# A change to a kernel

A Trainium2 kernel in Tile. Each change is traced through the code before it is run; then its result is given, and at the end why.

## The inputs

From the reference program:

~~~python
kernel_name = 'mk_gnn_ffn_d4_gnn_r16_bab3b4'
~~~

The reference program's inputs, by name, type and shape:

~~~text
x: float32 [625, 512]
src: int32 [20000]
dst: int32 [20000]
edge_attr_4: float32 [20000, 4]
edge_attr_8: float32 [20000, 8]
L0_gnn_W1: float32 [512, 512]
L0_gnn_b1: float32 [512]
L0_gnn_W2: float32 [512, 512]
L0_gnn_b2: float32 [512]
L0_ffn_Ws: float32 [512, 8]
L0_ffn_bs: float32 [8]
L0_ffn_W1: float32 [8, 512, 128]
L0_ffn_b1: float32 [8, 128]
L0_ffn_W2: float32 [8, 128, 512]
L0_ffn_b2: float32 [8, 512]
L1_gnn_W_up0: float32 [128, 128]
L1_gnn_W_up1: float32 [128, 128]
L1_gnn_W_mlp1: float32 [8, 64]
L1_gnn_W_mlp2: float32 [64, 64]
L1_gnn_W_mlp3: float32 [64, 64]
L1_gnn_W_mlp4: float32 [64, 512]
L1_gnn_W_out0: float32 [256, 128]
L1_gnn_W_out1: float32 [256, 128]
L1_ffn_W1: float32 [128, 512]
L1_ffn_b1: float32 [128]
L1_ffn_W2: float32 [128, 128]
L1_ffn_b2: float32 [128]
L1_ffn_W3: float32 [512, 128]
L1_ffn_b3: float32 [512]
L2_gnn_W: float32 [512, 1024]
L2_gnn_b: float32 [512]
L2_ffn_W_ih: float32 [4, 2048, 512]
L2_ffn_W_hh: float32 [4, 2048, 512]
L2_ffn_b_ih: float32 [4, 2048]
L2_ffn_b_hh: float32 [4, 2048]
L2_ffn_W_sel: float32 [4, 1536]
L2_ffn_b_sel: float32 [4]
L3_gnn_W_l: float32 [512, 512]
L3_gnn_b_l: float32 [512]
L3_gnn_W_r: float32 [512, 512]
L3_gnn_gamma: float32 [512]
L3_gnn_beta: float32 [512]
L3_ffn_w_q: float32 [512, 512]
L3_ffn_keys: float32 [8, 256, 2, 32]
L3_ffn_weight_down_embed: float32 [4096, 512]
L3_ffn_weight_up_embed: float32 [4096, 512]
~~~

## The kernel

This version passes the check below. Parts that the changes do not touch are left out, as marked.

~~~python
import math
from contextlib import ExitStack
import concourse.bass as bass
import concourse.tile as tile
from concourse import mybir
from concourse.bass import ds
from concourse.masks import make_identity
from concourse._compat import with_exitstack
F32 = mybir.dt.float32
BF16 = mybir.dt.bfloat16
F16 = mybir.dt.float16
I32 = mybir.dt.int32
# ... lines 13 to 15 left out
AX = mybir.AxisListType
PSUM = bass.MemoryType.PSUM
DRAM = bass.MemoryType.DRAM
PE = mybir.EngineType.PE
DVE = mybir.EngineType.DVE
N = 625
D = 512
P = 125
NT = N // P
# ... lines 25 to 32 left out
IGFO = [0, 2, 1, 3]
@with_exitstack
def kernel_body(ctx: ExitStack, tc: tile.TileContext, a: dict, out: bass.AP):
# ... lines 36 to 52 left out
    src_i = keep.tile([P, EJ], I32, name="src_i")
# ... lines 54 to 88 left out
    with tc.tile_pool(name="w0", bufs=1) as w0:
# ... lines 90 to 109 left out
        with tc.tile_pool(name="ab1", bufs=1) as ab1, tc.tile_pool(name="ab", bufs=4) as ab:
            dst_i = ab1.tile([P, EJ], I32, name="dst_i")
# ... lines 112 to 118 left out
            for o, w in HALVES:
                with tc.tile_pool(name="abps", bufs=1, space=PSUM) as abps:
                    acc = [abps.tile([P, w], F32, name=f"adj{i}") for i in range(NT)]
                    for j in range(EJ):
# ... lines 123 to 127 left out
                        for i in range(NT):
                            nc.tensor.matmul(acc[i], hs[:, tok(i)], hd,
                                             start=(j == 0), stop=(j == EJ - 1))
                    for i in range(NT):
                        nc.any.tensor_copy(adj[:, i, o:o + w], acc[i])
        with tc.tile_pool(name="l0", bufs=1) as l0, tc.tile_pool(name="l0w", bufs=2) as l0w, \
                tc.tile_pool(name="l0ps", bufs=2, space=PSUM) as psum:
            pc = psum.tile([P, NT], F32, name="cnt")
# ... lines 136 to 149 left out
            for i, (w, b) in enumerate(gw):
                aggregated(psum, nT, n)
                for t in range(NT):
                    ps = psum.tile([P, D], F32, name="mm")
# ... lines 154 to 162 left out
            for t in range(NT):
                nc.vector.tensor_tensor(adj[:, t, tok(t)], adj[:, t, tok(t)], ident[:P, :P],
                                        ALU.subtract)
                ps = psum.tile([P, P], F32, name="mm")
                nc.tensor.matmul(ps, icnt[:, t:t + 1].to_broadcast([P, P]), ident[:P, :P],
# ... lines 168 to 177 left out
            for t in range(NT):
                ps = psum.tile([P, 8], F32, name="cnt")
# ... lines 180 to 182 left out
                mx = l0w.tile([P, 1], F32, name="mx")
                nc.vector.tensor_reduce(mx, lg, AX.X, ALU.max, negate=True)
                ex = l0w.tile([P, 8], F32, name="ex")
                nc.scalar.activation(ex, lg, AF.Exp, bias=mx)
                sm = l0w.tile([P, 1], F32, name="sm")
                nc.vector.tensor_reduce(sm, ex, AX.X, ALU.add)
# ... lines 189 to 198 left out
            for e in range(8):
# ... lines 200 to 204 left out
                for t in range(NT):
                    ps = psum.tile([P, D], F32, name="mm")
                    product(ps, [(hT[:, tok(t)], fw2[:, e, :]),
                                 (ident[:8, e:e + 1].to_broadcast([8, P]), fb2)])
# ... lines 209 to 212 left out
    with tc.tile_pool(name="l1", bufs=1) as l1:
# ... lines 214 to 238 left out
        ends = l1.tile([1, 3, NT], I32, name="ends")
        with tc.tile_pool(name="l1u", bufs=1) as l1u, tc.tile_pool(name="l1uw", bufs=2) as l1uw, \
                tc.tile_pool(name="l1ups", bufs=2, space=PSUM) as psum:
# ... lines 242 to 244 left out
            for t in range(NT):
# ... lines 246 to 251 left out
                ps = psum.tile([P, 4, 128], F32, name="mm")
# ... lines 253 to 258 left out
            dg_i = l1u.tile([NG, EG * P], I32, name="dg_i")
            nc.sync.dma_start(dg_i, a["dst"].rearrange("(g e) -> g e", g=NG))
# ... lines 261 to 263 left out
            nc.vector.tensor_reduce(lh[:, 0:1], dg, AX.X, ALU.min)
            nc.vector.tensor_reduce(lh[:, 1:2], dg, AX.X, ALU.max)
# ... lines 266 to 275 left out
            fl = l1u.tile([1, 3, NT], F32, name="fl")
# ... lines 277 to 283 left out
            nc.vector.tensor_reduce(fl[:, 0, :], at_g, AX.X, ALU.min)
            nc.vector.tensor_scalar(fl[:, 0, :], fl[:, 0, :], float(NG), float(NG - 1), ALU.add,
# ... lines 286 to 289 left out
            nc.vector.tensor_reduce(fl[:, 1, :], at_g, AX.X, ALU.max)
            nc.vector.scalar_tensor_tensor(fl[:, 1, :], fl[:, 0, :], 1.0, fl[:, 1, :], ALU.add,
                                           ALU.max)
            nc.vector.tensor_scalar(fl[:, 2, :], fl[:, 0, :], float(2 * P), None, ALU.mult)
            nc.vector.tensor_scalar(fl[:, 0:2, :], fl[:, 0:2, :], float(EG), None, ALU.mult)
            nc.vector.tensor_copy(ends, fl)
        with tc.tile_pool(name="eg", bufs=2) as eg, \
                tc.tile_pool(name="emlp", bufs=4, space=PSUM) as emlp:
# ... lines 298 to 308 left out
        with tc.tile_pool(name="ed", bufs=1) as ed, \
                tc.tile_pool(name="eacc", bufs=1, space=PSUM) as eacc:
            acc = [[eacc.tile([P, 512], F32, name=f"acc{b}{k}") for k in range(2)]
# ... lines 312 to 314 left out
            hot = [ed.tile([P, P], F32, name=f"hot{b}") for b in range(2)]
# ... lines 316 to 320 left out
            who = ed.tile([P, EG], I32, name="who")
# ... lines 322 to 324 left out
            with tc.tile_critical(), ExitStack() as sems:
                te, ac, ve, gp = nc.tensor, nc.scalar, nc.vector, nc.gpsimd
                h3w = h3T.rearrange("p g e -> p (g e)")
                def semaphore(name):
                    return sems.enter_context(nc.semaphore(f"l1_{name}"))
                def take(engine, sem, n):
                    engine.wait_ge(sem, n).then_inc(sem, -n)
                p2d_t, p2d_s, p2a, p2e, e2p, a2p, a2p_h, d2a, d2p, d2d, d2g, g2g, g2d_arm = (semaphore(n) for n in (
                    "p2d_t", "p2d_s", "p2a", "p2e", "e2p", "a2p", "a2p_h", "d2a", "d2p", "d2d", "d2g", "g2g", "g2d_arm"))
                g2d = [semaphore(f"g2d{v}") for v in range(EG)]
                def loop(engine, kind, i):
                    cur, end = regs[kind]
                    engine.reg_load(cur, ends[0:1, 0, i:i + 1])
                    engine.reg_load(end, ends[0:1, 1, i:i + 1])
# ... lines 339 to 344 left out
                for i in range(NT):
                    name, only, cur, end = loop(gp, "g", i)
                    nc.br(name, engines=only)
                    with nc.body(name, valid_engines=only):
                        j = gp.snap(cur, min_val=0, max_val=EJ - EG)
                        for v in range(EG):
                            gp.tensor_copy(who[:, v:v + 1], src_i[:, ds(j + v, 1)]).wait_op(
                                d2g, v + 1, "sem-ge").then_inc(g2g, 1)
                            take(gp, g2g, 1)
# ... lines 354 to 359 left out
                        take(gp, d2g, EG)
                        gp.reg_add(cur, cur, EG)
                        gp.br_lt(cur, end, on_true=name, on_false=f"{name}_done")
                    nc.switch_bb(f"{name}_done")
                for i in range(NT):
                    name, only, cur, end = loop(ve, "d", i)
                    nc.br(name, engines=only)
                    with nc.body(name, valid_engines=only):
                        j = ve.snap(cur, min_val=0, max_val=EJ - EG)
                        for v in range(EG):
# ... lines 370 to 372 left out
                            ve.tensor_scalar(hot[b], nodes[:, tok(i)], dst_f[:, ds(j + v, 1)], None,
                                             ALU.is_equal).wait_op(p2d_s, v + 1, "sem-ge")
                            take(ve, g2d_arm, 1)
# ... lines 376 to 378 left out
                            ve.scalar_tensor_tensor(d2, se[v][:, 2, :], y[2], d1, ALU.mult,
                                                    ALU.add).wait_op(
                                d2d, 3 * v + 1, "sem-ge").then_inc(d2d, 1)
                            ve.tensor_tensor(
                                aw[b], tp[b][:, 0:256].rearrange("p (k v) -> p k v", k=2),
                                se[v][:, 0:1, :].to_broadcast([P, 2, 128]), ALU.mult).wait_op(
                                p2d_t, v + 1, "sem-ge").then_inc(d2a, 1)
                            ve.scalar_tensor_tensor(d3, se[v][:, 3, :], y[3], d2, ALU.mult,
                                                    ALU.add).wait_op(
                                d2d, 3 * v + 2, "sem-ge").then_inc(d2d, 1)
                            ve.scalar_tensor_tensor(
                                msg[b][1][:, 1:4, :],
                                tp[b][:, 256:384].unsqueeze(1).to_broadcast([P, 3, 128]), y[0],
                                se[v][:, 1:4, :], ALU.mult, ALU.mult).then_inc(d2g, 1)
                            ve.tensor_tensor(msg[b][1][:, 0, :], tp[b][:, 384:512], d3,
                                             ALU.mult).wait_op(
                                d2d, 3 * v + 3, "sem-ge").then_inc(d2p, 1)
                        take(ve, p2d_s, EG)
                        take(ve, p2d_t, EG)
                        take(ve, d2d, 3 * EG)
                        ve.reg_add(cur, cur, EG)
                        ve.br_lt(cur, end, on_true=name, on_false=f"{name}_done")
# ... lines 401 to 403 left out
                for i in range(NT):
                    name, only, cur, end = loop(ac, "a", i)
                    ac.reg_load(cg, ends[0:1, 2, i:i + 1])
                    nc.br(name, engines=only)
                    with nc.body(name, valid_engines=only):
                        j = ac.snap(cur, min_val=0, max_val=EJ - EG)
                        for v in range(EG):
# ... lines 411 to 416 left out
                            for m in range(4):
                                last = ac.activation(msg[b][0][:, m, :], aw[b][:, min(m, 1), :],
                                                     AF.Copy, scale=ea4[:, m, ds(j + v, 1)])
                                if m == 0:
                                    last.wait_op(d2a, v + 1, "sem-ge")
                            last.then_inc(a2p, 1)
                        take(ac, p2a, EG)
                        take(ac, d2a, EG)
                        ac.reg_add(cg, cg, 2 * P)
                        ac.reg_add(cur, cur, EG)
                        ac.br_lt(cur, end, on_true=name, on_false=f"{name}_done")
                    nc.switch_bb(f"{name}_done")
                    flat = [ms[k][:, i].rearrange("p m v -> p (m v)") for k in range(2)]
                    take(ac, p2e, 1)
                    ac.copy(flat[0], acc[i % 2][0])
                    ac.activation(flat[1][:, 0:128], acc[i % 2][1][:, 0:128], AF.Copy,
                                  scale=1.0 / math.sqrt(3.0))
                    ac.copy(flat[1][:, 128:512], acc[i % 2][1][:, 128:512]).then_inc(e2p, 1)
                def radial(v):
                    r = slice(64 * (v // 2), 64 * (v // 2) + 64)
                    mm = te.matmul(tp[v % 2], h3g[r, (v % 2) * P:(v % 2 + 1) * P], wm4[r, :],
                                   start=True, stop=True)
                    if v == 0:
                        mm.wait_op(a2p_h, 1, "sem-ge")
                    mm.then_inc(p2d_t, 1)
                def sums(i, v, n):
                    for k in range(2):
                        mm = te.matmul(acc[i % 2][k], hot[v % 2],
                                       msg[v % 2][k].rearrange("p m v -> p (m v)"), start=False,
                                       stop=False)
                        mm.wait_op(d2p if k else a2p, n, "sem-ge").then_inc(p2d_s if k else p2a, 1)
                te.sem_inc(p2d_s, 2)
                te.sem_inc(p2a, 2)
                for i in range(NT):
                    name, only, cur, end = loop(te, "p", i)
                    take(te, e2p, 1)
                    for k in range(2):
                        te.matmul(acc[i % 2][k], zb[:, 0:P], zb, start=True, stop=False)
# ... lines 455 to 458 left out
                    take(te, a2p, EG - 1)
                    take(te, a2p_h, 1)
                    take(te, d2p, EG - 1)
                    te.reg_add(cur, cur, EG)
                    te.br_lt(cur, end, on_true=name, on_false=f"{name}_last")
                    with nc.body(name, valid_engines=only):
# ... lines 465 to 469 left out
                        take(te, a2p, EG)
                        take(te, a2p_h, 1)
                        take(te, d2p, EG)
                        te.reg_add(cur, cur, EG)
                        te.br_lt(cur, end, on_true=name, on_false=f"{name}_last")
                    nc.switch_bb(f"{name}_last")
                    sums(i, EG - 1, 1)
                    take(te, a2p, 1)
                    take(te, d2p, 1)
                    for k in range(2):
                        mm = te.matmul(acc[i % 2][k], zb[:, 0:P], zb, start=False, stop=True)
                    mm.then_inc(p2e, 1)
        with tc.tile_pool(name="l1ow", bufs=2) as l1ow, \
                tc.tile_pool(name="l1ops", bufs=2, space=PSUM) as psum:
            scale = 1.0 / (math.sqrt(256.0) * 10.0)
            for t in range(NT):
# ... lines 486 to 493 left out
                ps = psum.tile([P, 4, 128], F32, name="mm")
# ... lines 495 to 501 left out
    with tc.tile_pool(name="w2", bufs=1) as w2:
        whh = w2.tile([128, 4 * 8192], F32, name="whh")
        steps = N - 1
        dt = 1.0 / steps
        with tc.tile_pool(name="rk", bufs=1) as rk, tc.tile_pool(name="rkw", bufs=3) as rkw:
# ... lines 507 to 515 left out
            for i in range(2):
                nc.sync.dma_start(b12[:, i:i + 1], a[f"L1_ffn_b{i + 1}"].unsqueeze(1))
# ... lines 518 to 520 left out
            nc.sync.dma_start(b3r, a["L1_ffn_b3"].unsqueeze(0))
# ... lines 522 to 528 left out
            with tc.tile_pool(name="rkps0", bufs=1, space=PSUM) as psum:
# ... lines 530 to 547 left out
            for t in vs:
                nc.vector.tensor_copy(t, v.to_broadcast([128, N]))
# ... lines 550 to 552 left out
            cnt = rk.tile([128, 1], F32, name="moved")
            flag = rk.tile([1, 1], I32, name="flag")
            with tc.tile_pool(name="rkps", bufs=1, space=PSUM) as psum:
                p2, p1 = ([psum.tile([128, 512], F32, name=f"{n}{i}") for i in range(3)]
                          for n in ("p2", "p1"))
                pf = psum.tile([1, 1], F32, name="pf")
                with tc.tile_critical(), ExitStack() as sems:
                    te, ac, ve = nc.tensor, nc.scalar, nc.vector
                    three = [PE, mybir.EngineType.Activation, DVE]
                    class Channel:
                        def __init__(self, name, reader):
                            self.sem = sems.enter_context(nc.semaphore(name))
                            self.reader, self.n = reader, 0
                        def mark(self, ins):
                            ins.then_inc(self.sem, 1)
                            self.n += 1
                            return self, self.n
                    def after(ins, token):
                        return ins.wait_op(token[0].sem, token[1], "sem-ge") if token else ins
                    def wait(engine, token):
                        return engine.wait_ge(token[0].sem, token[1])
                    channels = [Channel(f"rk_{n}", r) for n, r in (
                        ("a2p", te), ("p2a", ac), ("p2d", ve), ("d2a", ac), ("a2d", ve),
                        ("d2p", te), ("d2d", ve))]
                    a2p, p2a, p2d, d2a, a2d, d2p, d2d = channels
# ... lines 578 to 582 left out
                    with nc.body("rk_sweep", valid_engines=three):
                        ready = [None] * 3
                        for old, new in ((vs[0], vs[1]), (vs[1], vs[0])):
                            check = old is vs[1]
                            if check:
                                dd = d2d.mark(ve.tensor_tensor(
# ... lines 589 to 592 left out
                            for s in range(4):
                                got = []
                                for ch in chunks:
# ... lines 596 to 600 left out
                                    got.append(a2p.mark(after(g, ready[ch])))
                                got = [p2a.mark(after(te.matmul(
                                    p2[ch][:, 0:cw], w2T, gt[:, at(ch)], start=True, stop=True),
                                    got[ch])) for ch in chunks]
                                got = [(a2p if s < 3 else a2d).mark(after(ac.activation(
                                    ht[s][:, at(ch)], p2[ch][:, 0:cw], AF.Tanh, bias=b12[:, 1:2]),
                                    got[ch])) for ch in chunks]
                                if s < 3:
                                    got = [p2d.mark(after(te.matmul(
                                        p1[ch][:, 0:cw], w13, ht[s][:, at(ch)], start=True,
                                        stop=True), got[ch])) for ch in chunks]
                                    ready = [d2a.mark(after(ve.scalar_tensor_tensor(
# ... lines 613 to 619 left out
                                elif s == 2:
                                    sums = [d2d.mark(after(ve.scalar_tensor_tensor(
                                        st[:, at(ch)], ht[2][:, at(ch)], 2.0, ut[:, at(ch)],
                                        ALU.mult, ALU.add), sums[ch])) for ch in chunks]
                                elif s == 3:
                                    for ch in chunks:
                                        wait(ve, sums[ch])
                                        got[ch] = d2p.mark(after(ve.tensor_tensor(
                                            hs[:, at(ch)], st[:, at(ch)], ht[3][:, at(ch)],
                                            ALU.add), got[ch]))
                                    got = [p2d.mark(after(te.matmul(
                                        p1[ch][:, 0:cw], w13s, hs[:, at(ch)], start=True,
                                        stop=True), got[ch])) for ch in chunks]
                                    for ch in chunks:
                                        t = d2d.mark(after(ve.tensor_tensor_scan(
                                            new[:, at(ch, 1)], c3[:, 1:2].to_broadcast([128, cw]),
# ... lines 636 to 638 left out
                                if check and s == 0:
                                    dd = d2d.mark(after(ve.tensor_tensor(
                                        df, df, df, ALU.mult), dd))
                                elif check and s == 1:
                                    dd = d2p.mark(after(ve.scalar_tensor_tensor(
                                        big, big, 2.0 ** -40, df, ALU.max, ALU.is_lt,
                                        accum_out=cnt), dd))
                                elif check and s == 2:
                                    dd = p2d.mark(after(te.matmul(
                                        pf, cnt, ones[:, 0:1], start=True, stop=True), dd))
                                    dd = d2d.mark(after(ve.tensor_copy(flag, pf), dd))
                        d2p.mark(wait(ve, dd))
                        ready = d2a.mark(wait(ve, dd))
                        for c in channels:
                            c.reader.wait_ge(c.sem, c.n).then_inc(c.sem, -c.n)
                        for e, r in flags.items():
                            e.reg_load(r, flag[0:1, 0:1])
                            e.br_ne(r, 0, on_true="rk_sweep", on_false="rk_done")
                    nc.switch_bb("rk_done")
            with tc.tile_pool(name="rkps2", bufs=2, space=PSUM) as psum:
# ... lines 659 to 669 left out
                for t in range(NT):
                    ps = psum.tile([P, D], F32, name="mm")
# ... lines 672 to 674 left out
        with tc.tile_pool(name="l2", bufs=1) as l2, tc.tile_pool(name="l2w", bufs=2) as l2w, \
                tc.tile_pool(name="l2ps", bufs=2, space=PSUM) as psum:
# ... lines 677 to 679 left out
            nc.sync.dma_start(br, a["L2_gnn_b"].unsqueeze(0))
            for s in range(4):
                nc.sync.dma_start(whh[:, s * 8192:(s + 1) * 8192], a["L2_ffn_W_hhT"][s])
# ... lines 683 to 689 left out
            for t in range(NT):
                ps = psum.tile([P, D], F32, name="mm")
# ... lines 692 to 697 left out
        with tc.tile_pool(name="gxk", bufs=1) as gxk:
            nT = gxk.tile([128, NC, N], F32, name="nT")
            with tc.tile_pool(name="gxn", bufs=1) as gxn, \
                    tc.tile_pool(name="gxps0", bufs=2, space=PSUM) as psum:
# ... lines 702 to 704 left out
            with tc.tile_pool(name="gxw", bufs=2) as gxw, \
                    tc.tile_pool(name="gxps", bufs=3, space=PSUM) as psum:
# ... lines 707 to 722 left out
                for cb in range(16):
# ... lines 724 to 726 left out
                            "(c p) q -> p c q", p=128))
                    go = gxw.tile([128, N, 4], F32, name="go")
                    for b in range(4):
                        col = bi[:, cb * 4 + b:cb * 4 + b + 1]
                        for o, w in HALVES:
                            ps = psum.tile([128, w], F32, name="mm")
                            product(ps, [(wih[:, c, b * 128:(b + 1) * 128], nT[:, c, o:o + w])
                                         for c in range(NC)])
                            if o == 0:
                                nc.vector.tensor_scalar(go[:, o:o + w, b], ps, col, None, ALU.add)
                            else:
                                nc.scalar.activation(go[:, o:o + w, b], ps, AF.Identity, bias=col)
                    nc.scalar.dma_start(gx[:, cb], go)
        M, LC, CH = 8, (N - 1) // 8, 6
        with tc.tile_pool(name="ls", bufs=1) as ls, \
                tc.tile_pool(name="lsps", bufs=1, space=PSUM) as psum:
            xr = ls.tile([128, 8 * LC], F32, name="xr")
            nc.vector.memset(xr, 0.0)
            nc.sync.dma_start(xr[0:M], bass.AP(tensor=xl.tensor, offset=xl.offset + 8,
                                          ap=[[8 * LC, M], [1, 8 * LC]]))
            wsel = ls.tile([128, 8, 8], F32, name="wsel")
            nc.sync.dma_start(wsel, a["L2_ffn_W_selhc"])
            ring = ls.tile([128, 2, 16, M, CH, 4], F32, name="ring")
            seen = ls.tile([128, LC // CH, 2, 4 * M], F32, name="seen")
            cc = ls.tile([128, 8 * M + 1], F32, name="cc")
# ... lines 752 to 764 stand in the diff
            gm = ls.tile([128, 4, 4, 4, M], F32, name="gm")
            g2 = ls.tile([128, 2, 8 * M], F32, name="g2")
            gs = ls.tile([128, 16 * M], F32, name="gs")
            mx = ls.tile([M, 8], F32, name="mx")
            ix = ls.tile([M, 8], U32, name="ix")
            ix_f = ls.tile([M, 1], F32, name="ix_f")
# ... lines 771 to 780 stand in the diff
            nc.vector.memset(big, 0.0)
            moved = ls.tile([128, 1], F32, name="moved")
            nc.vector.memset(moved, 1.0)
            flag = ls.tile([1, 1], I32, name="flag")
            cell = ls.tile([M, 4, M], F32, name="cell")
            nc.gpsimd.iota(cell, pattern=[[1, 4], [0, M]], base=0, channel_multiplier=0,
                           allow_small_or_imprecise_dtypes=True)
# ... lines 788 to 803 stand in the diff
            s3 = [ls.tile([128, 4], F32, name=f"s3{i}") for i in range(3)]
            nc.scalar.activation(s3[0], g0[:, 0, :], AF.Sigmoid)
            nc.scalar.activation(s3[1], g0[:, 1, :], AF.Tanh)
            nc.vector.tensor_tensor(c0, s3[0], s3[1], ALU.mult)
            nc.scalar.activation(s3[1], c0, AF.Tanh)
            nc.scalar.activation(s3[2], g0[:, 3, :], AF.Sigmoid)
            nc.vector.tensor_tensor(h0, s3[1], s3[2], ALU.mult)
            nc.vector.tensor_copy(hall[:, 0, :], h0)
            nc.vector.tensor_copy(cs, c0.unsqueeze(2).to_broadcast([128, 4, M]))
            nc.vector.tensor_copy(h, h0.unsqueeze(2).to_broadcast([128, 4, M]))
            with tc.tile_critical(), ExitStack() as sems:
                def semaphore(name):
                    return sems.enter_context(nc.semaphore(f"ls_{name}"))
                def take(engine, sem, n):
                    engine.wait_ge(sem, n).then_inc(sem, -n)
                p2d, d2a, a2d, d2d, a2p, d2g, g2d, g2g = (semaphore(n) for n in (
                    "p2d", "d2a", "a2d", "d2d", "a2p", "d2g", "g2d", "g2g"))
                d2p_h, d2p_m, d2p_f, d2p_o = (semaphore(f"d2p_{n}") for n in "hmfo")
                p2d_e, d2p_e, d2a_e, d2g_e, d2s_e = (semaphore(f"{n}_e") for n in (
                    "p2d", "d2p", "d2a", "d2g", "d2s"))
                freed, filled, landed, s2d_e = (semaphore(n) for n in (
                    "freed", "filled", "landed", "s2d_e"))
                def back(engine, go_on, half, first, second, end):
                    if half == 0:
                        engine.br_eq(go_on, 0, on_true=end, on_false=second)
                    else:
                        engine.br_ne(go_on, 0, on_true=first, on_false=end)
                te = nc.tensor
# ... lines 832 to 837 stand in the diff
                    for k in ks:
# ... lines 839 to 853 stand in the diff
                        for k in range(4):
                            mm = te.matmul(pl, src[:, k, :], wsel[:, o + k, :], start=False,
                                           stop=(o == 0 and k == 3))
                            if k == 0:
                                mm.wait_op(sem, 1, "sem-ge")
                    mm.then_inc(p2d, 1)
                    te.br_eq(hot_r, 0, on_true="ls_hot0", on_false="ls_go1")
                for c in range(1, 4):
                    with nc.body(f"ls_go{c}", valid_engines=only):
                        te.br_eq(hot_r, c, on_true=f"ls_hot{c}",
# ... lines 864 to 886 stand in the diff
                    nxt = f"ls_if{c + 1}" if c < 3 else "ls_back0"
                    if c:
# ... lines 889 to 896 stand in the diff
                        if c < 3:
                            te.br_eq(hot_r, c, on_true=f"ls_rest{c}", on_false=f"ls_back{c + 1}")
                        else:
                            te.br("ls_rest3")
                with nc.body("ls_next", valid_engines=only):
                    for sem in (d2p_h, d2p_m, d2p_f, d2p_o, a2p):
                        take(te, sem, 1)
                    te.reg_add(at, at, 8)
                    te.reg_add(left, left, -1)
                    te.br_ne(left, 0, on_true="ls_step", on_false="ls_chunk")
                with nc.body("ls_chunk", valid_engines=only):
                    te.matmul(pcnt, moved, ones[:, 0:1], start=True, stop=True).wait_op(
                        d2p_e, 1, "sem-ge").then_inc(p2d_e, 1)
                    te.reg_mov(left, CH)
                    te.reg_load(go_on, flag[0:1, 0:1]).wait_op(d2p_e, 2, "sem-ge")
                    te.reg_load(hot_r, hi[0:1, 0:1])
                    take(te, d2p_e, 2)
                    te.br_eq(go_on, 0, on_true="ls_end", on_false="ls_wrap")
                with nc.body("ls_wrap", valid_engines=only):
                    te.br_lt(at, 8 * LC, on_true="ls_step", on_false="ls_zero")
                with nc.body("ls_zero", valid_engines=only):
                    te.reg_mov(at, 0)
                    te.br("ls_step")
                nc.switch_bb("ls_end")
                ve = nc.vector
                hot_v, on_v, t_v, s_v, pass_v = (ve.alloc_register(f"ls_v{n}") for n in range(5))
                only_v = [DVE]
                hallv = hall[:, 1:N, :].rearrange("p (m r) b -> p r b m", m=M)
                seenv = seen.rearrange("p k s n -> p (k s n)")
                class Count:
                    n = 0
                def mark(ins):
                    ins.then_inc(d2d, 1)
                    Count.n += 1
                    return Count.n
# ... lines 932 to 953 stand in the diff
                    if u == CH - 1:
# ... lines 955 to 986 stand in the diff
                    mark(ve.tensor_tensor(hallv[:, ds(t + u, 1)].rearrange("p r b m -> p (r b) m"),
                                          *flat, ALU.mult))
                ve.sem_inc(d2p_h, 1)
                for r, v in ((hot_v, 0), (t_v, 0), (s_v, 0), (pass_v, 0)):
                    ve.reg_mov(r, v)
                ve.reg_mov(on_v, 1)
                ve.br_ne(on_v, 0, on_true="ls_v", on_false="ls_vend")
                with nc.body("ls_v", valid_engines=only_v):
                    Count.n = 0
                    for u in range(CH):
# ... lines 997 to 1003 stand in the diff
                s0 = ve.snap(s_v, min_val=0, max_val=(LC // CH - 1) * 8 * M)
                old = seenv[:, ds(s0, 8 * M)].rearrange("p (s k m) -> p s k m", s=2, m=M)
                with nc.body("ls_same", valid_engines=only_v):
                    s0 = ve.snap(s_v, min_val=0, max_val=(LC // CH - 1) * 8 * M)
                    old = seenv[:, ds(s0, 8 * M)].rearrange("p (s k m) -> p s k m", s=2, m=M)
                    d4, b4 = (t.rearrange("p s (k m) -> p s k m", m=M) for t in (df, big))
                    Count.n = 0
                    mark(ve.tensor_tensor(d4[:, 0], h, old[:, 0], ALU.subtract))
                    n = mark(ve.tensor_tensor(d4[:, 1], cs, old[:, 1], ALU.subtract))
                    mark(ve.scalar_tensor_tensor(b4[:, 1], cs, 2.0 ** -40, cs, ALU.mult,
                                                 ALU.mult))
                    n = mark(after(ve.tensor_tensor(df, df, df, ALU.mult), n))
                    n = mark(after(ve.scalar_tensor_tensor(
                        df, big, 2.0 ** -40, df, ALU.max, ALU.is_lt, accum_out=moved), n))
                    ve.wait_ge(d2d, n).then_inc(d2d, -n)
                    ve.br("ls_keep")
                with nc.body("ls_keep", valid_engines=only_v):
                    s0 = ve.snap(s_v, min_val=0, max_val=(LC // CH - 1) * 8 * M)
                    old = seenv[:, ds(s0, 8 * M)].rearrange("p (s k m) -> p s k m", s=2, m=M)
                    Count.n = 0
                    mark(ve.tensor_copy(old[:, 0], h))
                    n = mark(ve.tensor_copy(old[:, 1], cs))
                    ve.wait_ge(d2d, n).then_inc(d2d, -n)
                    ve.reg_add(t_v, t_v, CH)
                    ve.reg_add(s_v, s_v, 8 * M)
                    ve.br_lt(t_v, LC, on_true="ls_tell", on_false="ls_pass")
                with nc.body("ls_pass", valid_engines=only_v):
# ... lines 1031 to 1034 left out
                    for i, (state_of, first) in enumerate(((h, h0), (cs, c0))):
                        mark(ve.tensor_copy(state_of[:, :, 1:M], state[:, i, :, 0:M - 1]))
                        n = mark(ve.tensor_copy(state_of[:, :, 0:1], first.unsqueeze(2)))
# ... lines 1038 to 1042 left out
                with nc.body("ls_tell", valid_engines=only_v):
                    ve.sem_inc(d2p_e, 1)
                    take(ve, s2d_e, 1)
                    ve.tensor_copy(flag, pcnt).wait_op(p2d_e, 1, "sem-ge").then_inc(d2d, 1)
                    ve.wait_ge(d2d, 1).then_inc(d2p_e, 1)
                    for sem in (d2a_e, d2g_e, d2s_e):
                        ve.sem_inc(sem, 1)
                    take(ve, d2d, 1)
                    take(ve, p2d_e, 1)
                    ve.reg_load(on_v, flag[0:1, 0:1])
                    ve.reg_load(hot_v, hi[0:1, 0:1])
                    ve.br_ne(on_v, 0, on_true="ls_v", on_false="ls_vend")
# ... lines 1055 to 1060 left out
                with nc.body("ls_a", valid_engines=only_a):
                    for u in range(CH):
                        ac.activation(col["si"], col["gig"][:, 0:4 * M], AF.Sigmoid).wait_op(
                            d2a, 4 * u + 1, "sem-ge")
                        ac.activation(col["tg"], col["gig"][:, 4 * M:8 * M], AF.Tanh).then_inc(
                            a2d, 1)
                        ac.activation(ff[:, 1:8 * M:2], col["gf"], AF.Sigmoid).wait_op(
                            d2a, 4 * u + 2, "sem-ge").then_inc(a2d, 1)
                        ac.activation(col["tc"], cc[:, 1:8 * M + 1:2], AF.Tanh).wait_op(
                            d2a, 4 * u + 3, "sem-ge").then_inc(a2p, 1)
                        ac.activation(col["so"], col["go"], AF.Sigmoid).wait_op(
                            d2a, 4 * u + 4, "sem-ge").then_inc(a2d, 1)
                    take(ac, d2a, 4 * CH)
                    take(ac, d2a_e, 1)
                    ac.reg_load(on_a, flag[0:1, 0:1])
                    ac.br_ne(on_a, 0, on_true="ls_a", on_false="ls_aend")
# ... lines 1077 to 1081 left out
                gp.br_ne(on_g, 0, on_true="ls_g0", on_false="ls_gend")
                for half in range(2):
                    with nc.body(f"ls_g{half}", valid_engines=only_g):
                        take(gp, filled, 1)
                        n = 0
                        for u in range(CH):
                            for g in range(2):
                                for q in range(2):
                                    ins = gp.tensor_tensor(
# ... lines 1091 to 1093 left out
                                        mbx[:, :, q].unsqueeze(2).to_broadcast([128, 4, 4, M]),
                                        ALU.mult)
                                    ins.wait_op(d2g, u + 1, "sem-ge").then_inc(g2g, 1)
                                gv = gm[:, :, 2 * g:2 * g + 2].rearrange(
                                    "p c g b m -> p c (g b m)")
                                gp.tensor_tensor(g2, gv[:, 0:2], gv[:, 2:4], ALU.add).wait_op(
                                    g2g, n + 2, "sem-ge").then_inc(g2g, 1)
                                gp.tensor_tensor(
                                    gs[:, g * 8 * M:(g + 1) * 8 * M], g2[:, 0], g2[:, 1],
                                    ALU.add).wait_op(g2g, n + 3, "sem-ge").then_inc(g2d, 1)
# ... lines 1104 to 1106 left out
                        take(gp, d2g, CH)
                        take(gp, d2g_e, 1)
                        gp.reg_load(on_g, flag[0:1, 0:1])
# ... lines 1110 to 1115 left out
                def fill(half, r):
                    for c in range(16):
                        sy.dma_start(ring[:, half, c].rearrange("p m r b -> p m (r b)"),
                                     gxv[:, c, :, ds(r, 4 * CH)]).then_inc(landed, 16)
                    take(sy, landed, 16 * 16)
# ... lines 1121 to 1123 left out
                sy.reg_mov(next_s, 4 * CH)
                sy.reg_mov(on_s, 1)
                sy.br_ne(on_s, 0, on_true="ls_s1", on_false="ls_send")
                for half in (1, 0):
                    with nc.body(f"ls_s{half}", valid_engines=only_s):
                        fill(half, sy.snap(next_s, min_val=0, max_val=4 * (LC - CH)))
                        sy.reg_add(next_s, next_s, 4 * CH)
                        sy.br_lt(next_s, 4 * LC, on_true=f"ls_sw{half}", on_false=f"ls_sz{half}")
# ... lines 1132 to 1134 left out
                    with nc.body(f"ls_sw{half}", valid_engines=only_s):
                        take(sy, freed, 1)
                        take(sy, d2s_e, 1)
                        sy.reg_load(on_s, flag[0:1, 0:1]).then_inc(s2d_e, 1)
                        back(sy, on_s, 1 - half, "ls_s1", "ls_s0", "ls_send")
                nc.switch_bb("ls_send")
    with tc.tile_pool(name="l3", bufs=1) as l3:
# ... lines 1142 to 1156 left out
        with tc.tile_pool(name="l3g", bufs=1) as l3g, tc.tile_pool(name="l3w", bufs=2) as l3w, \
                tc.tile_pool(name="l3ps", bufs=2, space=PSUM) as psum:
            for t in range(NT):
                ps = psum.tile([P, 4, 128], F32, name="mm")
# ... lines 1161 to 1197 left out
            for t in range(NT):
                ps = psum.tile([P, NC, 128], F32, name="mm")
# ... lines 1200 to 1203 left out
        with tc.tile_pool(name="pr", bufs=1) as pr, tc.tile_pool(name="prw", bufs=2) as prw, \
                tc.tile_pool(name="prps", bufs=2, space=PSUM) as psum:
# ... lines 1206 to 1217 left out
            for t in range(NT):
# ... lines 1219 to 1224 left out
                for h in range(8):
# ... lines 1226 to 1242 left out
                    nc.vector.tensor_tensor(sc, v0.unsqueeze(2).to_broadcast([P, 16, 16]),
                                            f0.unsqueeze(1).to_broadcast([P, 16, 16]), ALU.add)
# ... lines 1245 to 1256 left out
                    nc.vector.scalar_tensor_tensor(ex, rest, BIG, ex, ALU.is_equal, ALU.mult,
                                                   accum_out=sm)
# ... lines 1259 to 1271 left out
def _layout(inputs):
    import numpy as np
    g = {k: np.asarray(v) for k, v in inputs.items()}
    as_is = ["x", "dst", "L0_gnn_W1", "L0_gnn_b1", "L0_gnn_W2", "L0_gnn_b2",
# ... lines 1276 to 1281 left out
    o["srcT"], o["dstT"] = (g[k].reshape(EJ, P).T for k in ("src", "dst"))
# ... lines 1283 to 1288 left out
    whh = g["L2_ffn_W_hh"].reshape(4, 4, 4, 128, 4, 4, 32)[:, IGFO]
    o["L2_ffn_W_hhT"] = whh.transpose(0, 4, 6, 5, 2, 1, 3).reshape(4, 128, 8192)
# ... lines 1291 to 1319 left out
~~~

## The check

Each version is built for the chip and then run in the instruction-level simulator with its race detector on. The run must end, and the outputs must be finite and agree with the reference within bounds. A version can fail by a data race, a semaphore race, a deadlock, NaN or inf, wrong values, a read of memory that it has not written, or a refusal by the build. The simulator fills memory that was never written with NaN and refuses most reads of bytes that still belong to an earlier tile. Tile gives a tile its slot at its first write; tiles of one tag take their slots in the order in which the code first writes them, while other ready work may be reordered; a deadlock over slots is found when the kernel is built.

## Change 1, to the kernel above

~~~diff
--- before.py
+++ after.py
@@ -752,13 +752,10 @@
             cs = cc[:, 1:8 * M + 1].rearrange("p (k m two) -> p k m two", k=4, two=2)[:, :, :, 0]
             ff = ls.tile([128, 8 * M], F32, name="ff")
             nc.vector.memset(ff, 0.0)
-            hh = ls.tile([128, 4, 2 * M], F32, name="hh")
-            hm = ls.tile([128, 4, 4, 2 * M], F32, name="hm")
-            nc.vector.memset(hh, 0.0)
-            nc.vector.memset(hm, 0.0)
-            h = hh[:, :, 0:M]
+            h = ls.tile([128, 4, M], F32, name="h")
+            hm = ls.tile([128, 4, 4, M], F32, name="hm")
             col = {n: ls.tile([128, w], F32, name=n) for n, w in
-                   (("tig", 256), ("tf", 128), ("to", 128), ("gig", 8 * M), ("gf", 4 * M),
+                   (("tig", 256), ("tf", 128), ("to", 128), ("tx", 512), ("gig", 8 * M), ("gf", 4 * M),
                     ("go", 4 * M), ("si", 4 * M), ("tg", 4 * M), ("tc", 4 * M), ("so", 4 * M))}
             mbx = ls.tile([128, 4, 4, M], F32, name="mbx")
             hot_m = ls.tile([128, M], F32, name="hot_m")
@@ -771,10 +768,11 @@
             md = ls.tile([M, 4, M], F32, name="md")
             cnt = ls.tile([1, 8], F32, name="cnt")
             nc.vector.memset(cnt, -1.0)
+            nc.vector.memset(cnt[:, 4:5], 1.0)
             hx, hi = ls.tile([1, 8], F32, name="hx"), ls.tile([1, 8], U32, name="hi")
             hi_f = ls.tile([1, 1], F32, name="hi_f")
-            fl_f = ls.tile([1, 8], F32, name="fl")
-            fl = fl_f.bitcast(I32)
+            fl = ls.tile([1, 8], F32, name="fl")
+            cells = ls.tile([1, 1], F32, name="cells")
             state = ls.tile([128, 2, 4, M], F32, name="state")
             df = ls.tile([128, 2, 4 * M], F32, name="df")
             big = ls.tile([128, 2, 4 * M], F32, name="big")
@@ -788,16 +786,24 @@
             cell0 = ls.tile([1, 4], F32, name="cell0")
             nc.gpsimd.iota(cell0, pattern=[[1, 4]], base=0, channel_multiplier=0,
                            allow_small_or_imprecise_dtypes=True)
-            cold = ls.tile([1, 4], F32, name="cold")
-            nc.vector.tensor_scalar(cold, cell0, 0.0, None, ALU.is_gt)
+            bit = ls.tile([1, 4], F32, name="bit")
+            for c in range(4):
+                nc.vector.memset(bit[:, c:c + 1], 2.0 ** c)
+            cold = ls.tile([1, 5], F32, name="cold")
+            nc.vector.memset(cold[:, 4:5], 2.0 ** 23)
+            nc.vector.tensor_copy(cold[:, 0:4], bit)
+            nc.vector.memset(cold[:, 0:1], 0.0)
             pl = psum.tile([M, 8], F32, name="pl")
             mb = psum.tile([128, 4, M], F32, name="mb")
             pcnt = psum.tile([1, 1], F32, name="pcnt")
             pig = psum.tile([128, 512], F32, name="pig")
             pf = psum.tile([128, 512], F32, name="pf")
             po = psum.tile([128, 512], F32, name="po")
-            for t in (pig, pf, po):
+            px = psum.tile([128, 512], F32, name="px")
+            for t in (pig, pf, po, px):
                 nc.vector.memset(t, 0.0)
+            zero = ls.tile([1, 512], BF16, name="zero")
+            nc.vector.memset(zero, 0.0)
             g0 = ls.tile([128, 4, 4], F32, name="g0")
             nc.sync.dma_start(g0, gx[:, 0:4, 0, :])
             c0, h0 = ls.tile([128, 4], F32, name="c0"), ls.tile([128, 4], F32, name="h0")
@@ -832,6 +838,7 @@
                 at, left, any_r, hot_r, go_on = (te.alloc_register(f"ls_{n}") for n in (
                     "at", "left", "any", "hot", "go_on"))
                 in_c = [te.alloc_register(f"ls_in{c}") for c in range(4)]
+                none = 0x4B000000
                 only = [PE]
                 def gates(c, lhs, dst, o, w, ks, first, last):
                     mms = []
@@ -839,15 +846,21 @@
                         for j in range(4):
                             p0 = c * 8192 + (k * 4 + j) * 512 + o
                             mms.append(te.matmul(
-                                dst[32 * j:32 * j + 2 * M, 0:w], lhs[:, k, :], whh[:, p0:p0 + w],
+                                dst[32 * j:32 * j + M, 0:w], lhs[:, k, :], whh[:, p0:p0 + w],
                                 start=(first and k == 0), stop=(last and k == 3),
                                 tile_position=(0, 32 * j)))
                     return mms
                 te.reg_mov(at, 0)
                 te.reg_mov(left, CH)
                 te.reg_mov(hot_r, 0)
+                def others(start):
+                    for j in range(4):
+                        mm = te.matmul(px[32 * j:32 * j + M], zero[:, 0:M], zero, start=start,
+                                       stop=not start, tile_position=(0, 32 * j))
+                    return mm
                 te.br_ne(left, 0, on_true="ls_step", on_false="ls_end")
                 with nc.body("ls_step", valid_engines=only):
+                    others(True)
                     step = te.snap(at, min_val=0, max_val=8 * (LC - 1))
                     te.matmul(pl, ident[:, 0:M], xr[:, ds(step, 8)], start=True, stop=False)
                     for src, o, sem in ((cs, 4, a2p), (h, 0, d2p_h)):
@@ -864,23 +877,24 @@
                                  on_false=f"ls_go{c + 1}" if c < 3 else "ls_hot0")
                 for c in range(4):
                     with nc.body(f"ls_hot{c}", valid_engines=only):
-                        gates(c, hh, pig, 0, 256, (0, 1), True, False)
+                        gates(c, h, pig, 0, 256, (0, 1), True, False)
                         te.matmul(mb.rearrange("p c m -> p (c m)"), ones[0:M, :],
                                   md.rearrange("p c m -> p (c m)"), start=True, stop=True).wait_op(
                             d2p_m, 1, "sem-ge").then_inc(p2d, 1)
-                        gates(c, hh, pig, 0, 256, (2,), True, False)
-                        gates(c, hh, pf, 256, 128, range(3), True, False)
-                        gates(c, hh, po, 384, 128, (0,), True, False)
-                        te.reg_load(any_r, fl[0:1, 4:5]).wait_op(d2p_f, 1, "sem-ge")
-                        te.br_eq(any_r, 0, on_true=f"ls_rest{c}", on_false="ls_more")
+                        gates(c, h, pig, 0, 256, (2,), True, False)
+                        gates(c, h, pf, 256, 128, range(3), True, False)
+                        gates(c, h, po, 384, 128, (0,), True, False)
+                        te.reg_load(any_r, cells.bitcast(I32)).wait_op(d2p_f, 1, "sem-ge")
+                        te.br_eq(any_r, none, on_true=f"ls_rest{c}", on_false="ls_more")
                     with nc.body(f"ls_rest{c}", valid_engines=only):
+                        others(False).then_inc(p2d, 1)
                         for dst, o, w, ks in ((pig, 0, 256, (3,)), (pf, 256, 128, (3,)),
                                               (po, 384, 128, (1, 2, 3))):
-                            gates(c, hh, dst, o, w, ks, True, True)[-1].then_inc(p2d, 1)
+                            gates(c, h, dst, o, w, ks, True, True)[-1].then_inc(p2d, 1)
                         te.br("ls_next")
                 with nc.body("ls_more", valid_engines=only):
-                    for k in range(4):
-                        te.reg_load(in_c[k], fl[0:1, k:k + 1])
+                    for c in range(4):
+                        te.reg_alu(in_c[c], any_r, 1 << c, ALU.bitwise_and)
                     te.wait_ge(d2p_o, 1)
                     te.br_eq(in_c[0], 0, on_true="ls_if1", on_false="ls_add0")
                 for c in range(4):
@@ -889,8 +903,7 @@
                         with nc.body(f"ls_if{c}", valid_engines=only):
                             te.br_eq(in_c[c], 0, on_true=nxt, on_false=f"ls_add{c}")
                     with nc.body(f"ls_add{c}", valid_engines=only):
-                        for dst, o, w in ((pig, 0, 256), (pf, 256, 128), (po, 384, 128)):
-                            gates(c, hm[:, c], dst, o, w, range(4), False, False)
+                        gates(c, hm[:, c], px, 0, 512, range(4), False, False)
                         te.br(nxt)
                 for c in range(4):
                     with nc.body(f"ls_back{c}", valid_engines=only):
@@ -932,22 +945,21 @@
                 def after(ins, n, sem=None):
                     return ins.wait_op(sem or d2d, n, "sem-ge")
                 def step(u):
-                    n = mark(after(ve.max(mx, pl), 5 * u + 1, p2d))
+                    n = mark(after(ve.max(mx, pl), 6 * u + 1, p2d))
                     n = mark(after(ve.max_index(ix, mx, pl), n))
                     n = mark(after(ve.tensor_copy(ix_f, ix[:, 0:1]), n))
                     after(ve.scalar_tensor_tensor(
                         md, cell, ix_f, ident[0:M, 0:M].unsqueeze(1).to_broadcast([M, 4, M]),
                         ALU.is_equal, ALU.mult), n).then_inc(d2p_m, 1)
                     n = mark(after(ve.tensor_copy(
-                        mbx, mb.unsqueeze(2).to_broadcast([128, 4, 4, M])), 5 * u + 2, p2d))
+                        mbx, mb.unsqueeze(2).to_broadcast([128, 4, 4, M])), 6 * u + 2, p2d))
                     ve.wait_ge(d2d, n).then_inc(d2g, 1)
                     n = mark(ve.tensor_reduce(cnt[:, 0:4], mbx[0:1, :, 0, :], AX.X, ALU.add))
-                    n = mark(after(ve.scalar_tensor_tensor(fl_f[:, 0:4], cnt[:, 0:4], 0.0, cold,
-                                                           ALU.is_gt, ALU.mult), n))
-                    after(ve.tensor_reduce(fl_f[:, 4:5], fl_f[:, 0:4], AX.X, ALU.max),
-                          n).then_inc(d2p_f, 1)
+                    after(ve.scalar_tensor_tensor(
+                        fl[:, 0:5], cnt[:, 0:5], 0.0, cold, ALU.is_gt, ALU.mult,
+                        accum_out=cells), n).then_inc(d2p_f, 1)
                     ve.tensor_tensor(
-                        hm[:, :, :, M:2 * M], h.unsqueeze(1).to_broadcast([128, 4, 4, M]),
+                        hm, h.unsqueeze(1).to_broadcast([128, 4, 4, M]),
                         mbx, ALU.mult).then_inc(d2p_o, 1)
                     mark(ve.tensor_copy(hot_m, mbx.rearrange("p c g m -> p (c g m)")[:, ds(ve.snap(
                         hot_v, min_val=0, max_val=3) * (4 * M), M)]))
@@ -955,32 +967,34 @@
                         n = mark(ve.max(hx, cnt))
                         n = mark(after(ve.max_index(hi, hx, cnt), n))
                         n = mark(after(ve.tensor_copy(hi_f, hi[:, 0:1]), n))
-                        mark(after(ve.tensor_scalar(cold, cell0, hi_f, None, ALU.not_equal), n))
+                        mark(after(ve.scalar_tensor_tensor(cold[:, 0:4], cell0, hi_f, bit,
+                                                           ALU.not_equal, ALU.mult), n))
+                    tx = col["tx"].rearrange("p (k r) -> p k r", r=32)
                     def gate(name, acc, w, o, p):
                         k = w // 32
-                        t, g = (col[f"{x}{name}"] for x in "tg")
-                        tv = t.rearrange("p (k r) -> p k r", r=32)
+                        t, g = (col[f"{q}{name}"] for q in "tg")
                         hot = hot_m.bitcast(I32)
-                        n = mark(after(ve.transpose(t, acc[:, 0:w]), 5 * u + p, p2d))
+                        n = mark(after(ve.transpose(t, acc[:, 0:w]), 6 * u + p, p2d))
                         if name != "o":
                             ve.wait_ge(g2d, 2 * u + (1 if name == "ig" else 2))
                         n = mark(after(ve.copy_predicated(
-                            tv[:, :, M:2 * M], hot.unsqueeze(1).to_broadcast([128, k, M]),
-                            tv[:, :, 0:M]), n))
+                            tx[:, o:o + k, 0:M], hot.unsqueeze(1).to_broadcast([128, k, M]),
+                            t.rearrange("p (k r) -> p k r", r=32)[:, :, 0:M]), n))
                         ins = ve.tensor_tensor(g.rearrange("p (k m) -> p k m", m=M),
-                                               tv[:, :, M:2 * M],
+                                               tx[:, o:o + k, 0:M],
                                                gs[:, o * M:(o + k) * M].rearrange(
                                                    "p (k m) -> p k m", m=M), ALU.add)
                         after(ins, n).then_inc(d2a, 1)
-                    gate("ig", pig, 256, 0, 3)
-                    gate("f", pf, 128, 8, 4)
+                    mark(after(ve.transpose(col["tx"], px), 6 * u + 3, p2d))
+                    gate("ig", pig, 256, 0, 4)
+                    gate("f", pf, 128, 8, 5)
                     mark(after(ve.tensor_tensor(cc[:, 2:8 * M + 1:2], col["si"], col["tg"],
                                                 ALU.mult), 3 * u + 1, a2d))
                     n = Count.n
                     ve.wait_ge(d2d, n)
                     after(ve.tensor_tensor_scan(cc[:, 0:8 * M], ff, cc[:, 1:8 * M + 1], 0.0,
                                                 ALU.mult, ALU.add), 3 * u + 2, a2d).then_inc(d2a, 1)
-                    gate("o", po, 128, 12, 5)
+                    gate("o", po, 128, 12, 6)
                     flat = [col[x].rearrange("p (b m) -> p b m", m=M) for x in ("so", "tc")]
                     after(ve.tensor_tensor(h, *flat, ALU.mult), 3 * u + 3, a2d).then_inc(d2p_h, 1)
                     t = ve.snap(t_v, min_val=0, max_val=LC - CH)
@@ -997,7 +1011,7 @@
                         step(u)
                     steps_n = Count.n
                     ve.wait_ge(d2d, steps_n).then_inc(d2d, -steps_n)
-                    take(ve, p2d, 5 * CH)
+                    take(ve, p2d, 6 * CH)
                     take(ve, a2d, 3 * CH)
                     take(ve, g2d, 2 * CH)
                     ve.br_lt(pass_v, 1, on_true="ls_keep", on_false="ls_same")
~~~

### Trace

1. The diff, hunk by hunk.
 - Tiles: `hh` and the double-width `hm` become `h` [128,4,8] and `hm` [128,4,4,8], and their memsets go. `tx` [128,512] is added.
 - Flags: `cnt[:, 4:5]` is set to 1. `fl` becomes plain F32, and `cells` [1,1] is new.
 - Setup: `bit`, five-wide `cold`, PSUM tile `px` and BF16 `zero` [1,512] are added.
 - PE: `gates` writes M rows per column tile. New `others(start)` writes `px`, called at the top of `ls_step` and in `ls_rest`.
 - PE flags: `any_r` loads `cells`, is compared with 0x4B000000, and is masked by `reg_alu`. `ls_add` writes `px` with w=512.
 - DVE: the `p2d` stride goes from 5 to 6, the flag chain uses `accum_out=cells`, `px` is transposed into `tx`, and `gate` merges through `copy_predicated`. The take becomes `6 * CH`.

2. Space. PSUM tiles in `lsps` are pl, mb, pcnt, pig, pf, po, px: seven with one bank each, of eight. SBUF grows by 2048 (`tx`) + 1024 (`zero`) + a few small tiles, and loses 512 + 128 bytes. The growth is small, so no sum is needed.

3. Flag word. Does `cells` decode properly? `cold` is (0,2,4,8,2^23) with cell 0 hot. `fl[:,0:5]` is (cnt>0)*cold, and with `cnt[4]=1` the last term is always 2^23. With an additive accumulator the float is 2^23 + mask, whose bits are 0x4B000000 + mask. `te.br_eq(any_r, none, ...)` tests mask 0, and `1 << c` extracts bit c. All sums are exact in fp32. The later update `cold[:, 0:4] = (cell0 != hi_f) * bit` leaves column 4 alone. This closes.

4. Could the constant 1 in `cnt[4]` win the `ve.max(hx, cnt)`? The four counts sum to M=8, so the largest is at least 2, above 1. Index 4 is never chosen.

5. `p2d` counts per step: pl 1, mb 2, `others(False)` 3, pig 4, pf 5, po 6. DVE waits 6u+1, 6u+2, 6u+3 for `px`, then 4, 5, 6. At u=5 the last value is 36, equal to `take(ve, p2d, 6 * CH)`. One increment comes from each side on both the hot-only path and the `ls_more` path, since both end in an `ls_rest`. The count closes.

6. Values in `px`. `others(True)` has start=True on four quadrants, clearing the bits of the bank there and writing zeros; `ls_add` accumulates with start=False; `others(False)` adds zero and signals. The Trainium skill's PSUM page states that a later matmul without `first_mm` adds where the bit is set, so the sum is right. Rows 8 to 31 of each quadrant hold the memset zeros. The 32x32 transpose puts block k of `px` at columns 32k of `tx`; offsets 0, 8, 12 match ig, f, o. `copy_predicated` replaces the hot lanes from `t`. Layout is consistent.

7. New reads and their writers. `h` gets `tensor_copy(h, h0...)` before the loop, `hm` is written whole by DVE before `d2p_o`, and `tx` is written whole by the transpose before `gate`. `cells` is written before `d2p_f`, which the PE load waits on. `zero` is memset before the critical section. No unwritten read appears. Operand legality of `zero` (K=1, BF16 on both sides, N=512, one bank) raises no conflict with the rules given.

8. WAR on `px` between steps. The reader is DVE: `ve.transpose(col["tx"], px)` waiting only on `p2d` 6u+3. The next writer is PE: `others(True)`, the first thing in `ls_step`, with no `wait_op` of its own. Which wait on PE, between `others(False)` of step u and `others(True)` of step u+1, covers the transpose?
 - After `others(False).then_inc(p2d,1)` PE runs the remaining gates: 4 pig, 4 pf and 12 po matmuls, none waiting on DVE.
 - `ls_next` takes `d2p_h, d2p_m, d2p_f, d2p_o, a2p` by 1 each.
 - `d2p_m`, `d2p_f` and `d2p_o` are raised by DVE before the `px` transpose in its program, so they order nothing after it.

9. Does the take of `d2p_h` help? At u=0 the value is 1 from `ve.sem_inc(d2p_h, 1)`. The matmul on `h` waits for 1 without decrementing, so the take in `ls_next` is met by that initial 1. DVE's increment after `tensor_tensor(h, ...)` in step 0 is what the `h` matmul in step 1 needs, and that matmul stands after `others(True)`. In a middle step, u=2 to u=3, the increment left over is the one from step 1, and it is taken again before the step-2 transpose need be done.

10. And `a2p`? Its raiser is the ACT `tc` activation, late in each step. The `cs` matmul of step 0 waits for 1, and ACT's first in-loop increment depends on that same PE step through `d2a`. So an initial increment must exist (the lines before `ls_a` are left out), and the count runs one behind exactly as `d2p_h` does. The take is met by the older increment.

11. The boundary u=5 to the next chunk differs: `ls_chunk` waits `d2p_e`, which DVE raises after the whole of `ls_v`, so that pair is ordered. Pairs 0-1 to 4-5 are not.

12. Why the other accumulators are safe: the first `gates` on pig, pf and po stands in `ls_hot`, after the `pl` matmuls that wait on `a2p` and `d2p_h`. `h` is written by DVE after all its transposes of that step, so those waits cover them. `pl`'s unwaited first matmul is covered because `d2p_m` follows both reads of `pl` in the data chain. Only `px` is opened above these waits.

13. Effect: PE may zero `px` while DVE transposes it, or before. The skill's PSUM page names a TensorE write and a VectorE read on one bank and quadrant as a collision, and its rule is to semaphore-guard PSUM by bank × quadrant. A race detector needs only the missing order, which is absent whatever the timing.

14. Remaining places. `hm` is rewritten by DVE only after `p2d` 6(u+1)+2, which follows PE's reads of it in order. `cells` is rewritten after `p2d` 6(u+1)+1, likewise after the load. `tx` and `t` are read and written on DVE; ordering by `n` covers the RAW. `fl` is used only as output.

15. Weighing. Flags, counts, layout and space close. The single fault is `others(True)` at the head of `ls_step`, unordered with the previous step's `ve.transpose(col["tx"], px)`. It is met at the first transition between steps, on every schedule. The forecast is a data race on the `px` bank.

Verdict before the run: it fails with a data race (chance of passing: 6 in 100).

### Result

The version failed with a data race.

~~~text
PsumBankConflict: PSUM bank conflict (core 0): PE WRITE(px_6719) and the earlier DVE READ(px_6719) both use PSUM bank 6, partitions 0-31, and nothing orders them: the earlier instruction is DVE instruction #2504 and engine PE is only synchronized with DVE instructions through #2502.
Prior Instruction I-7108 : DVE StreamTranspose wait:S[ls_p2d]>=3 out=[dt.float32@tx_6668_set:[[512, 128], [1, 512]]] in=[dt.float32@px_6719_set:[[512, 128], [1, 512]]]  update:S[ls_d2d]++1
Current Instruction I-6748 :  PE Matmult out=[dt.float32@px_6719_set:[[512, 8], [1, 512]]] in=[dt.bfloat16@zero_6724_set:[[512, 1], [1, 512]], dt.bfloat16@zero_6724_set:[[512, 1], [1, 8]]] start_tensor_calc=True stop_tensor_calc=False tile_size=(32, 32) tile_position=(0, 0) 
~~~

## Trying a fix

Steps 8 to 13 found it: PE instruction I-6748, the first matmul of `others(True)`, reopens `px_6719` while the transpose I-7108, DVE #2504, lies beyond PE's knowledge, which ends at #2502. The opening belongs behind the `d2p_h` wait, where step 12 places the other accumulators.

~~~diff
--- before.py
+++ after.py
@@ -861,5 +861,4 @@
                 te.br_ne(left, 0, on_true="ls_step", on_false="ls_end")
                 with nc.body("ls_step", valid_engines=only):
-                    others(True)
                     step = te.snap(at, min_val=0, max_val=8 * (LC - 1))
                     te.matmul(pl, ident[:, 0:M], xr[:, ds(step, 8)], start=True, stop=False)
@@ -871,4 +870,5 @@
                                 mm.wait_op(sem, 1, "sem-ge")
                     mm.then_inc(p2d, 1)
+                    others(True)
                     te.br_eq(hot_r, 0, on_true="ls_hot0", on_false="ls_go1")
                 for c in range(1, 4):
~~~

The `h` matmul's `d2p_h` wait needs the previous step's `h` write, which DVE issues after its `px` transpose, so the four zero matmuls follow that read. They still precede `ls_add` and `others(False)` on every path. No semaphore count or tile changes. The remaining risk is a fault after step 0, such as the masked merge or the once-per-chunk `cold` update; both recount cleanly, so a pass is expected. Chance of passing: 88 in 100.

The patched version passed the check.

The pass confirms that the read of `px` now precedes its reopening in the simulator; the patched version was not run on a chip. The patch cures the fault. It gives up opening `px` while the PE still waits for `h`, and keeps the rest of the change. The head of each `ls_hot` body, also behind the `d2p_h` wait, would be another place. The two hunks were tested only together.

## Why change 1 failed

By the PSUM page of the Trainium skill, a TensorE write and a VectorE read of one bank and quadrant need a semaphore between them. Before the change the cold cells were added into `pig`, `pf` and `po`, whose first matmuls in `ls_hot` stand behind the state waits. By that page a chip that overlaps the two accesses raises `PSUM_COLLISION` and returns wrong data; an early zeroing would lose sums. This was not run.

The trace in hindsight. The forecast was right. Steps 8 to 10 decided it: each semaphore taken in `ls_next` was shown either to be raised before the transpose or to be met by an older increment. The recounts hold: `p2d` reaches 36 at u=5, the matmuls after `others(False)` number 4, 4 and 12, and PSUM holds seven tiles. Step 12's "Only `px` is opened above these waits" is too wide: the first `pl` matmul has `start=True` and also stands above them, covered by `d2p_m` as that step says. Step 3 assumed "an additive accumulator" for `accum_out`; step 10 inferred the initial `a2p` increment, since the lines before `ls_a` are left out. The patched version keeps the flag word, the `copy_predicated` merge and the BF16 `zero` operand, and its pass supports those in the simulator. No second fault showed.

To carry over. When a PSUM accumulator is reopened in each step of a loop, check that a wait on the PE before that first write can only be met after the other engine's read of the previous step. A take that an increment from before that read satisfies does not order it.
